# A change to a kernel

A Trainium2 kernel in Tile for eight cores. Each change is traced through the code before it is run; then its result is given, and at the end why.

## The inputs

From the reference program:

~~~python
kernel_name = 'mk_conv_attn_hybrid_d2_conv_nchw128_r4_6133c3'
~~~

The reference program's inputs, by name, type and shape, before any split over the cores:

~~~text
x: bfloat16 [16, 32, 56, 56]
L0_conv_w2: bfloat16 [32, 32, 1, 3]
L0_conv_p6w: bfloat16 [1, 32, 7, 1]
L0_conv_w7: bfloat16 [32, 1, 1, 5]
L0_conv_w8: bfloat16 [32, 1, 5, 5]
L0_conv_p9w: bfloat16 [1, 1, 7, 32]
L1_attn_Wq: bfloat16 [32, 32]
L1_attn_bq: bfloat16 [32]
L1_attn_Wk: bfloat16 [32, 32]
L1_attn_bk: bfloat16 [32]
L1_attn_Wv: bfloat16 [32, 32]
L1_attn_bv: bfloat16 [32]
L1_ffn_router_w: bfloat16 [32, 8]
L1_ffn_router_b: bfloat16 [8]
L1_ffn_expert_w: bfloat16 [8, 32, 32]
L1_ffn_expert_b: bfloat16 [8, 32]
~~~

## The kernel

This version passes the check below. Parts that the changes do not touch are left out, as marked.

~~~python
import ml_dtypes
import numpy as np
import concourse.bass as bass
import concourse.tile as tile
from concourse import mybir
AF = mybir.ActivationFunctionType
ALU = mybir.AluOpType
AX = mybir.AxisListType
BF = mybir.dt.bfloat16
F32 = mybir.dt.float32
I32 = mybir.dt.int32
C = 32
NB = 4
TB = 784
W = 56
R = 14
HALO = 4
PW = 68
XSW = 64
HC = 0.375
T2W = 60
NCH = 7
CN = [128] * 6 + [16]
NWARM = 40
TOP, BURST, KEEP = 850, 5000, 1600
GUARD = 4900.0
def input_shard_spec():
    return {"x": (("core_a", "core_b", "hbm"), None, None, None)}
def _consts():
# ... lines 30 to 58 left out
    for a in parts:
        offs.append((o, o + a.shape[1]))
        o += a.shape[1]
    return np.concatenate(parts, 1).astype(ml_dtypes.bfloat16), offs
def _sel():
    sel = np.zeros((32, 8, 128), np.float32)
    for q in range(4):
        for e in range(8):
            sel[8 * q + e, e, 32 * q:32 * q + 32] = 1.0
    return sel.astype(ml_dtypes.bfloat16)
def kernel(tc, ins, outs):
# ... lines 70 to 75 left out
    V, A, P_, PE, SY = nc.vector, nc.scalar, nc.gpsimd, nc.tensor, nc.sync
    from contextlib import ExitStack
    with ExitStack() as es:
# ... lines 79 to 83 left out
        psU = es.enter_context(tc.psum_pool(name="psU", bufs=1))
        psM = es.enter_context(tc.psum_pool(name="psM", bufs=1))
        def r4(ap, n=4):
            return ap.unsqueeze(1).to_broadcast([ap.shape[0], n, ap.shape[1]])
        def b3(ap):
            return ap.rearrange("p (b f) -> p b f", b=4)
        def bc(ap, n):
            return ap.unsqueeze(2).to_broadcast([ap.shape[0], ap.shape[1], n])
        def r3(ap, n=4):
            return ap.unsqueeze(2).to_broadcast([ap.shape[0], ap.shape[1], n, ap.shape[2]])
        xrs = [sp.tile([128, 22, W], BF, name=f"xr{s}") for s in range(2)]
        xws = [sp.tile([128, XSW, W], BF, name=f"xw{s}") for s in range(2)]
        XG = sp.tile([128, 22, PW], BF, name="XG")
        XS = sp.tile([128, XSW, XSW], BF, name="XS")
        T2 = sp.tile([128, 20, T2W], BF, name="T2")
        tb = sp.tile([128, 896], F32, name="tb")
        sqt = sp.tile([128, 28, 33], F32, name="sqt")
        def load_xr(s, engs):
            for b in (0, 1, 2, 3):
                r0, r1 = max(0, 14 * b - HALO), min(56, 14 * b + R + HALO)
                d0 = r0 - (14 * b - HALO)
                engs[b].dma_start(out=xrs[s][32 * b:32 * b + 32, d0:d0 + (r1 - r0), :], in_=x[s, :, r0:r1, :])
        def load_xw(s, engs):
            for q in range(4):
                v = q % 2
                engs[q].dma_start(out=xws[s][32 * q:32 * q + 32, 4 - 2 * v:60 - 2 * v, :], in_=x[s, :, :, :])
        one = cp.tile([128, 1], F32, name="one")
        V.memset(one[:], 1.0)
        junk = cp.tile([128, 1], F32, name="junk")
        A.activation(junk[:], one[:], AF.Exp)
        load_xr(0, [SY, SY, A, A])
        cst = cp.tile([128, cnp.shape[1]], BF, name="cst")
# ... lines 116 to 118 left out
        w2n = cp.tile([32, 32, 3], BF, name="w2n")
        A.dma_start(out=w2n[:], in_=ins["L0_conv_w2"].rearrange("o c h w -> o c (h w)"))
        wx = cp.tile([128, 7, 7], BF, name="wx")
        P_.memset(wx[:], 0.0)
        wdw = cp.tile([32, 12], BF, name="wdw")
        SY.dma_start(out=wdw[:, 0:5], in_=ins["L0_conv_w7"].rearrange("c o h w -> c (o h w)"))
        SY.dma_start(out=wdw[:, 5:12], in_=ins["L0_conv_p6w"].rearrange("o c k z -> (o c) (k z)"))
        p9 = cp.tile([128, 7, 32], BF, name="p9")
# ... lines 127 to 132 left out
        wqk = cp.tile([32, 64], BF, name="wqk")
        SY.dma_start(out=wqk[:, 0:32], in_=ins["L1_attn_Wq"][:, :])
        SY.dma_start(out=wqk[:, 32:64], in_=ins["L1_attn_Wk"][:, :])
        bqt = cp.tile([1, 32], BF, name="bqt")
        SY.dma_start(out=bqt[:], in_=ins["L1_attn_bq"][:].unsqueeze(0))
        wcat = cp.tile([32, 296], BF, name="wcat")
        bcat = cp.tile([1, 296], BF, name="bcat")
# ... lines 140 to 145 left out
        SEL = cp.tile([32, 8, 128], BF, name="SEL")
# ... lines 147 to 166 left out
        KT = [sp.tile([128, 896], BF, name=f"KT{s}") for s in range(2)]
        KT2 = [sp.tile([32, 2, 64], BF, name=f"KT2{s}") for s in range(2)]
        TTA = [sp.tile([128, 2, 32], BF, name=f"TTA{s}") for s in range(2)]
        TT = [sp.tile([128, 28, 32], BF, name=f"TT{s}") for s in range(2)]
        TR = [sp.tile([128, 28, 32], F32, name=f"TR{s}") for s in range(2)]
        TBB = [sp.tile([128, 896], BF, name=f"TBB{s}") for s in range(2)]
        tlo = sp.tile([128, 896], BF, name="tlo")
        QR = [sp.tile([128, 7, 512], BF, name=f"QR{s}") for s in range(2)]
        QM = [sp.tile([128, 4, 64], BF, name=f"QM{s}") for s in range(2)]
        UB = [sp.tile([128, 896], BF, name=f"UB{s}") for s in range(2)]
# ... lines 177 to 182 left out
        def rsqrt(v, n, pre):
            yi = wk.tile([128, n], I32, name=pre + "yi")
            V.tensor_scalar(yi[:], v.bitcast(I32), -0.5, 1597463007.0, op0=ALU.mult, op1=ALU.add)
            y = yi[:].bitcast(F32)
            a = wk.tile([128, n], F32, name=pre + "ra")
            V.tensor_tensor(a[:], y, y, op=ALU.mult)
            z = wk.tile([128, n], F32, name=pre + "rz")
            V.tensor_tensor(z[:], a[:], v, op=ALU.mult)
            w = wk.tile([128, n], F32, name=pre + "rw")
            V.scalar_tensor_tensor(w[:], z[:], -10.0 / 3.0, z[:], op0=ALU.add, op1=ALU.mult)
            o = wk.tile([128, n], F32, name=pre + "ro")
            V.scalar_tensor_tensor(o[:], w[:], 5.0, y, op0=ALU.add, op1=ALU.mult)
            return o[:]
        class Banks:
            def __init__(self, fast):
                self.fast, self.k, self.t, self.pre = fast, 0, None, []
            def get(self):
                if self.pre:
                    return self.pre.pop(0)
                k = self.k % self.fast if self.fast else 6
                self.k += 1
                if k in (0, 3):
                    self.t = psS.tile([128, 3, 512], F32, name="S3")
                if k < 6:
                    return self.t[:, k % 3, :]
                m = psM.tile([128, 512], F32, name="M")
                return m[:]
        Kc = {}
        load = [0]
        Kc["W2"] = cp.tile([128, 3, 128], BF, name="W2")
        V.memset(Kc["W2"][:], 0.0)
        wz = cp.tile([128, 512], BF, name="wz")
        V.memset(wz[:], 0.0)
        wps = psM.tile([128, 512], F32, name="M")
# ... lines 217 to 219 left out
        def prep_a(bk):
            Kc["CMf"] = CMf = cp.tile([128, 128], F32, name="CMf")
            V.tensor_copy(CMf[:], CM)
        def prep_b(bk):
            w2r = cp.tile([32, 3, 4, 32], BF, name="w2r")
            V.tensor_copy(w2r[:], r3(w2n[:].rearrange("o c j -> o j c")))
            b = bk.get()
            for j in range(3):
                PE.matmul(b[:, 32 * j:32 * j + 32], w2r[:, j, :, :].rearrange("p a b -> p (a b)"), ID[0:32, 0:32],
                          start=True, stop=True)
            W2 = Kc["W2"]
            for q in range(4):
                A.copy(W2[32 * q:32 * q + 32, :, 32 * q:32 * q + 32], b[32 * q:32 * q + 32, 0:96].rearrange("p (j o) -> p j o", j=3))
        def prep_c(bk):
            Kc["IDF"] = IDF = cp.tile([128, 128], F32, name="IDF")
# ... lines 235 to 237 left out
            Kc["wd4"] = wd4 = cp.tile([128, 12], F32, name="wd4")
            V.tensor_copy(wd4[:], b[:, 0:12])
            Kc["W8"] = W8 = cp.tile([128, 9, 32], BF, name="W8")
# ... lines 241 to 243 left out
            Kc["W7"] = W7 = cp.tile([128, 5, 128], BF, name="W7")
            P_.tensor_tensor(W7[:], r4(ID, 5), bc(wd4[:, 0:5], 128), op=ALU.mult)
            sc = -1.0 / (np.sqrt(3136.0) * np.sqrt(224.0))
            pm = cp.tile([128, 7, 32], F32, name="pm")
            V.scalar_tensor_tensor(pm[:], p9[:], float(sc), bc(wd4[:, 5:12], 32), op0=ALU.mult, op1=ALU.mult)
            Kc["PM"] = PM = cp.tile([128, 7, 4, 32], F32, name="PM")
# ... lines 250 to 252 left out
            Kc["CTF"] = CTF = cp.tile([128, 128], F32, name="CTF")
            V.tensor_copy(CTF[:], CTR)
        def prep_d():
            tl = psS.tile([128, 3, 512], F32, name="S3")
            t2 = tl[:, 2, :]
            b0 = tl[:, 0, :]
            PE.matmul(b0[:, 0:296], D4[0:32, :], wcat[:], start=True, stop=False)
            PE.matmul(b0[:, 0:296], E0[0:1, :], bcat[:], start=False, stop=True)
            b1 = tl[:, 1, :]
            PE.matmul(b1[0:32, 0:32], wqk[:, 0:32], DI[0:32, 0:32], start=True, stop=False)
            PE.matmul(b1[0:32, 0:32], bqt[:], E0[0:1, 0:32], start=False, stop=True)
            PE.matmul(b1[0:32, 32:64], wqk[:, 0:32], DI[0:32, 32:64], start=True, stop=True)
            PE.matmul(b1[0:32, 64:128], wqk[:, 32:64], DI[0:32, :], start=True, stop=True)
            qkT = cp.tile([32, 128], F32, name="qkT")
            V.tensor_copy(qkT[:], b1[0:32, 0:128])
            qT4 = cp.tile([32, 128], F32, name="qT4")
            V.tensor_copy(b3(qT4[:]), r4(qkT[:, 0:32]))
            b = t2[:, 0:128]
            PE.matmul(b[:, 0:128], qT4[:], r4(qkT[:, 64:96]), start=True, stop=True)
            Gf = cp.tile([128, 128], F32, name="Gf")
            V.scalar_tensor_tensor(Gf[:], b[:, 0:128], float(1 / np.sqrt(32.0)), GM, op0=ALU.mult, op1=ALU.mult)
            Kc["bmf"] = bmf = cp.tile([128, 4], F32, name="bmf")
            V.tensor_copy(bmf[:], b3(BM)[:, :, 0])
            Kc["GB"] = GB = cp.tile([128, 4, 128], BF, name="GB")
            P_.tensor_tensor(GB[:], r4(Gf[:]), bc(bmf[:], 128), op=ALU.mult)
            qs = cp.tile([32, 33], F32, name="qs")
            V.tensor_scalar(qs[:, 0:32], qkT[:, 32:64], 8.0, None, op0=ALU.mult)
            V.tensor_scalar(qs[:, 32:33], qkT[:, 0:1], float(np.sqrt(2.0)), None, op0=ALU.mult)
            b = t2[:, 128:512]
            PE.matmul(b[0:33, 0:32], qs[:], qkT[:, 96:128], start=True, stop=True)
            bs = cp.tile([33, 32], F32, name="bs")
            V.tensor_copy(bs[:], b[0:33, 0:32])
            V.tensor_tensor(bs[:], bs[:], bs[:], op=ALU.mult)
            PE.matmul(b[0:1, 64:96], Kc["CTF1"][0:33, :], bs[:], start=True, stop=True)
            bsum = cp.tile([1, 2], F32, name="bsum")
            V.tensor_reduce(bsum[:, 0:1], b[0:1, 64:96], axis=AX.X, op=ALU.add)
            flag = cp.tile([1, 1], I32, name="flag")
            V.tensor_scalar(flag[:], bsum[:, 0:1], GUARD, None, op0=ALU.is_gt)
            Kc["flag"] = flag
            wv = cp.tile([128, 32], F32, name="wv")
            rm = cp.tile([128, 1], F32, name="rm")
            V.tensor_reduce(rm[:], b0[:, 0:32], axis=AX.X, op=ALU.add)
            V.tensor_scalar(rm[:], rm[:], 1.0 / 32, None, op0=ALU.mult)
            V.tensor_scalar(wv[:], b0[:, 0:32], rm[:], None, op0=ALU.subtract)
            Kc["Wv"] = Wv = cp.tile([128, 4, 34], BF, name="Wv")
            V.tensor_tensor(Wv[:, :, 0:32], r4(wv[:]), b3(BM), op=ALU.mult)
            V.tensor_copy(Wv[:, :, 32], DEN)
            V.tensor_scalar(Wv[:, :, 33], bmf[:], rm[:], None, op0=ALU.mult)
            Kc["Wr"] = Wr = cp.tile([128, 4, 8], F32, name="Wr")
            wrt = cp.tile([128, 8], F32, name="wrt")
            V.tensor_tensor(wrt[:], b0[:, 32:40], TIE, op=ALU.add)
            V.tensor_tensor(Wr[:], r4(wrt[:]), b3(BM)[:, :, 0:8], op=ALU.mult)
            Kc["Wh"] = Wh = cp.tile([128, 32], BF, name="Wh")
            P_.tensor_copy(Wh[:], Wr[:].rearrange("p a b -> p (a b)"))
            Kc["Wl"] = Wl = cp.tile([128, 32], BF, name="Wl")
            P_.tensor_tensor(Wl[:], Wr[:].rearrange("p a b -> p (a b)"), Wh[:], op=ALU.subtract)
            Kc["WE"] = WE = cp.tile([128, 8, 128], BF, name="WE")
            wec = cp.tile([128, 256], BF, name="wec")
            A.copy(wec[:], b0[:, 40:296])
            P_.tensor_tensor(WE[:].rearrange("p e (a b) -> p e a b", a=4), r3(wec[:].rearrange("p (e c) -> p e c", e=8)),
                             b3(BM).unsqueeze(1).to_broadcast([128, 8, 4, 32]), op=ALU.mult)
        Kc["CTF1"] = one
        ready = set()
        def prologue(s, safe=False):
            first = s == 0 and not safe
            w7 = first
            xr, xw = xrs[s], xws[s]
            if not first and not safe:
                load_xr(s, [SY] * 4)
                load_xw(s, [SY] * 4)
                yield "d", 6
            bk = Banks(7 if first else 0)
            def cpy(o, i, act):
                if first and act:
                    A.copy(o, i)
                else:
                    V.tensor_copy(o, i)
            st = wk.tile([128, 2, 6], F32, name="st")
# ... lines 331 to 333 left out
            mv = wk.tile([128, 2], F32, name="mv")
            V.bn_aggr(mv[:], st[:].rearrange("p a b -> p (a b)"))
            V.scalar_tensor_tensor(mv[:, 1:2], mv[:, 0:1], mv[:, 0:1], mv[:, 1:2], op0=ALU.mult, op1=ALU.add)
            if first:
                prep_a(bk)
            else:
# ... lines 340 to 342 left out
            me = wk.tile([128, 2], F32, name="me")
            V.tensor_copy(me[:], b[:, 0:2])
            nv = wk.tile([128, 1], F32, name="nv")
            V.scalar_tensor_tensor(nv[:], me[:, 0:1], me[:, 0:1], me[:, 1:2], op0=ALU.mult, op1=ALU.subtract)
            vv = wk.tile([128, 1], F32, name="vv")
            V.tensor_scalar(vv[:], nv[:], -1.0, 1e-5, op0=ALU.mult, op1=ALU.add)
            rq = rsqrt(vv[:], 1, "gn")
            rs = wk.tile([128, 1], F32, name="rs")
            V.tensor_scalar(rs[:], rq, HC, None, op0=ALU.mult)
            nb = wk.tile([128, 1], F32, name="nb")
# ... lines 353 to 356 left out
            xg = XG
            if first:
                prep_b(bk)
            W2 = Kc["W2"]
            yield "p", 3
            def stacked(h):
                o, i = XS[64 * h:64 * h + 64, 2:60, 4 - 2 * h:60 - 2 * h], xw[64 * h:64 * h + 64, 2:60, :]
                V.tensor_scalar(o, i, rs[64 * h:64 * h + 64], nb[64 * h:64 * h + 64], op0=ALU.mult, op1=ALU.add)
                P_.memset(XS[64 * h:64 * h + 32, 2:4, :], 0.0)
                P_.memset(XS[64 * h + 32:64 * h + 64, 58:60, :], 0.0)
            GT = wk.tile([124, 7, 4, 128], BF, name="GT")
            xgf = xg[:].rearrange("p r w -> p (r w)")
            for r0 in (0, 2, 4, 6):
# ... lines 370 to 377 left out
                cpy(GT[:, r0:r0 + nr, :, :].rearrange("p r g m -> p (r g m)"), b[0:124, 0:nr * 512], r0 in (2, 6))
                if r0 == 0 and first:
                    prep_c(bk)
                if r0 in (2, 4) and not first:
                    stacked(r0 // 2 - 1)
                load[0] = 512 * nr
                yield "p", 1
            for i, (q0, q1) in enumerate(((0, 7), (7, 14), (14, 20))):
                b = bk.get()
                n = (q1 - q0) * W
                for j in range(3):
                    PE.matmul(b[:, 0:n], W2[:, j, :], xg[:, 1 + q0:1 + q1, 3 + j:3 + j + W], start=j == 0, stop=j == 2)
                (A.copy if first else V.tensor_copy)(T2[:, q0:q1, 2:2 + W], b[:, 0:n].rearrange("p (r w) -> p r w", w=W))
                load[0] = 1176
                yield ("p", 1) if i < 2 else ("P", 1)
            if first:
                stacked(0)
                stacked(1)
            acc = wk.tile([128, 784], F32, name="acc")
            a3 = acc[:].rearrange("p (r w) -> p r w", w=W)
            def side(i):
                for kx in ((0, 1), (2, 3), (4,))[i]:
                    V.scalar_tensor_tensor(a3, T2[:, 3:17, kx:kx + W], Kc["wd4"][:, kx:kx + 1],
                                           xr[:, HALO:HALO + R, :] if kx == 0 else a3, op0=ALU.mult, op1=ALU.add)
            b = bk.get()
            k = 0
            for r in range(7):
                for q in range(4):
                    for z in range(4):
                        PE.matmul(b[32 * z:32 * z + 32, 0:128], GT[:, r, 3, 32 * q:32 * q + 32], GT[:, r, :, 32 * q:32 * q + 32],
                                  start=k == 0, stop=k == 27)
                    k += 1
                if r % 2:
                    if not first:
                        side(r // 2)
                    load[0] = 1024
                    yield ("h", 1) if r == 5 else ("H", 1)
            GG = wk.tile([128, 7, 32], F32, name="GG")
            V.tensor_copy(GG[:, 0:4, :].rearrange("p g a -> p (g a)"), b[:, 0:128])
            V.transpose(GG[:, 4:7, :].rearrange("p g a -> p (g a)"), GG[:, 0:3, :].rearrange("p g a -> p (g a)"))
            W10 = wk.tile([128, 7, 128], BF, name="W10")
            for m0, m1 in ((0, 4), (4, 7)):
                V.tensor_tensor(W10[:, m0:m1].rearrange("p k (a b) -> p k a b", a=4), r3(GG[:, m0:m1, :]), Kc["PM"][:, m0:m1], op=ALU.mult)
            if first:
                prep_d()
                X = psS.tile([128, 3, 512], F32, name="S3")
                Y = psU.tile([128, 512], F32, name="U")
                bk.pre = [X[:, 0, :], X[:, 1, :], X[:, 2, :], Y[:]]
            load[0] = 512
            yield "P", 2
            cens, ys = [None, None], [None, None]
            GS = ((0, 3), (3, 7))
            kf = float(HC * np.sqrt(32.0))
            def conv_t2(h):
                o = oo[h]
                if w7:
                    for kx in range(5):
                        PE.matmul(o, Kc["W7"][:, kx, :], T2[:, 3 + 7 * h:10 + 7 * h, kx:kx + W], start=False, stop=False,
                                  skip_group_check=True)
                        if kx == 2:
                            load[0] = 1176
                            yield "H", 1
                for m in range(7):
                    ky = m if m < 4 else 10 - m
                    PE.matmul(o, W10[:, m, :], T2[:, ky + 7 * h:ky + 7 * h + 7, 2:2 + W], start=False, stop=m == 6,
                              skip_group_check=True)
                    if m == 2 and (not w7 or first):
                        load[0] = 1176
                        yield "h", 1
                    if w7 and not first and m in (0, 3):
                        load[0] = 1176
                        yield ("H" if m == 0 else "h"), 1
                load[0] = 1176
                tbh, TBh = tb[:, 392 * h:392 * h + 392], TBB[s][:, 392 * h:392 * h + 392]
                if w7:
                    V.tensor_tensor(tbh.rearrange("p (r w) -> p r w", w=W), o.rearrange("p (r w) -> p r w", w=W),
                                    xr[:, HALO + 7 * h:HALO + 7 * h + 7, :], op=ALU.add)
                else:
                    V.tensor_tensor(tbh, o, acc[:, 392 * h:392 * h + 392], op=ALU.add)
                P_.tensor_copy(TBh, tbh)
                f0 = 384 if first else 0
                P_.tensor_tensor(tlo[:, 392 * h + f0:392 * h + 392], tbh[:, f0:], TBh[:, f0:], op=ALU.subtract)
                yield ("P" if h == 0 and not first else "p"), 1
            oo = []
            def conv_t8(h):
                o = bk.get()[:, 0:392]
                oo.append(o)
                for k in range(9):
                    for q in range(4):
                        PE.matmul(o[32 * q:32 * q + 32], Kc["W8"][:, k, :],
                                  XS[:, 14 * q + 7 * h + 4 * (k // 3):14 * q + 7 * h + 4 * (k // 3) + 7, 4 * (k % 3):4 * (k % 3) + W],
                                  start=k == 0, stop=False, skip_group_check=True)
                    if k % 3 == 2:
                        load[0] = 1176
                        yield "H", 1
            yield from conv_t8(0)
            if not first:
                yield from conv_t2(0)
                yield from conv_t8(1)
                yield from conv_t2(1)
            def ln_a(gi):
                c0, c1 = GS[gi]
                nt = c1 - c0
                ng = 4 * nt
                b = bk.get()
                load[0] = 256 * nt
                for c in range(c0, c1):
                    bb = b[:, 128 * (c - c0):128 * (c - c0) + 128]
                    if first:
                        PE.matmul(bb, tb[:, 128 * c:128 * c + 128], Kc["CTF"][:, 0:128], start=True, stop=True)
                    else:
                        PE.matmul(bb, TBB[s][:, 128 * c:128 * c + 128], CTR, start=True, stop=False)
                        PE.matmul(bb, tlo[:, 128 * c:128 * c + 128], CTR, start=False, stop=True)
                cen = b[:, 0:128 * nt].rearrange("p (g c) -> p g c", c=32)
                sg = sqt[:, 4 * c0:4 * c1, :]
                if first:
                    A.activation(sg[:, :, 0:32], cen, AF.Square)
                else:
                    V.tensor_copy(TR[s][:, 4 * c0:4 * c1, :], cen)
                    cen = TR[s][:, 4 * c0:4 * c1, :]
                    P_.tensor_tensor(sg[:, :, 0:32], cen, cen, op=ALU.mult)
                cens[gi] = cen
                yield ("p", 1) if gi == 0 else ("d", 2)
            def ln_b(gi):
                c0, c1 = GS[gi]
                ng = 4 * (c1 - c0)
                var = wk.tile([128, ng], F32, name=f"var{gi}")
                V.tensor_reduce(var[:], sqt[:, 4 * c0:4 * c1, :], axis=AX.X, op=ALU.add)
                ys[gi] = y = rsqrt(var[:], ng, f"l{gi}")
                V.scalar_tensor_tensor(TT[s][:, 4 * c0:4 * c1, 1:32], cens[gi][:, :, 1:32], kf, bc(y, 31), op0=ALU.mult, op1=ALU.mult)
                yield "p", 1
            def ln_c(gi):
                c0, c1 = GS[gi]
                bT = bk.get().bitcast(BF)
                tt2 = TT[s][:].rearrange("p g c -> p (g c)")
                for c in range(c0, c1):
                    PE.transpose(bT[:, 128 * (c - c0):128 * (c - c0) + 128], tt2[:, 128 * c:128 * c + 128], ID)
                cpy(KT[s][:, 128 * c0:128 * c1], bT[:, 0:128 * (c1 - c0)], True)
                load[0] = 512
                yield "p", 1
            def ln_d(gi):
                c0, c1 = GS[gi]
                ng = 4 * (c1 - c0)
                ff = wk.tile([128, ng], F32, name=f"ff{gi}")
                V.tensor_scalar(ff[:], ys[gi], kf, 1.0, op0=ALU.mult, op1=ALU.add)
                V.tensor_tensor(TR[s][:, 4 * c0:4 * c1, :], cens[gi], bc(ff[:], 32), op=ALU.mult)
                yield "p", 1
            def query(c):
                b = bk.get()
                n = CN[c]
                for q in range(4):
                    PE.matmul(b[:, q * n:(q + 1) * n], Kc["GB"][:, q, :], KT[s][:, 128 * c:128 * c + n], start=True, stop=True)
                cpy(QR[s][:, c, 0:4 * n], b[:, 0:4 * n], c % 2 == 0)
                ready.add((s, "q", c))
                load[0] = 4 * n
                yield "p", 1
            def d(g):
                for _, w in g:
                    yield "d", w
            if first:
                yield from conv_t2(0)
                yield from ln_a(0)
                yield from ln_b(0)
                yield from ln_c(0)
                yield from query(0)
                bk = Banks(0)
                yield from d(ln_d(0))
                first = False
                yield "split", 0
                yield "p", 1
                yield from query(1)
                yield from conv_t8(1)
                yield from conv_t2(1)
                yield from query(2)
                yield from ln_a(1)
                yield from ln_b(1)
                yield from ln_c(1)
            else:
                yield "p", 2
                yield from ln_a(0)
                yield from ln_a(1)
                yield from d(ln_b(0))
                yield from ln_b(1)
                yield from ln_c(0)
                yield from ln_c(1)
                for c in (0, 1, 2):
                    yield from query(c)
                yield from d(ln_d(0))
            ready.add((s, "k1"))
            for q in range(4):
                V.tensor_copy(KT2[s][:, :, 16 * q:16 * q + 16], r4(KT[s][32 * q:32 * q + 32, 768:784], 2))
            yield from ln_d(1)
            b = bk.get().bitcast(BF)
            PE.transpose(b[:, 0:32], KT2[s][:].rearrange("p a b -> p (a b)"), ID[0:32, 0:32])
            V.tensor_copy(TTA[s][0:64, 0, :], b[0:64, 0:32])
            V.tensor_copy(TTA[s][64:128, 1, :], b[64:128, 0:32])
            ready.add((s, "t"))
            yield "p", 1
            for c in range(3, 7):
                yield from query(c)
            if safe:
                guard(s)
            V.tensor_tensor(QM[s][:], r4(QR[s][:, 6, 0:64]), bc(Kc["bmf"][:], 64), op=ALU.mult)
            ready.add((s, "m"))
            yield "d", 1
        def guard(s):
            bk = Banks(0)
            for c in range(7):
                n = CN[c]
                mx = wk.tile([128, 4, 8], F32, name="mx")
                for b in range(4):
                    for kq in range(4):
                        for hh, (k0, k1) in enumerate(((0, 512), (512, 784))):
                            t = bk.get()
                            PE.matmul(t[0:n, 0:k1 - k0], QR[s][32 * kq:32 * kq + 32, c, b * n:(b + 1) * n],
                                      KT[s][32 * kq:32 * kq + 32, k0:k1], start=True, stop=True)
                            V.tensor_reduce(mx[0:n, b, 2 * kq + hh:2 * kq + hh + 1], t[0:n, 0:k1 - k0], axis=AX.X, op=ALU.max)
                m4 = wk.tile([128, 4], F32, name="m4")
                V.tensor_reduce(m4[0:n], mx[0:n], axis=AX.X, op=ALU.max)
                ml = wk.tile([128, 4, 128], BF, name="ml")
                V.tensor_tensor(ml[0:n], r4(E0[0:n, :]), bc(m4[0:n], 128), op=ALU.mult)
                t = bk.get()
                for b in range(4):
                    PE.matmul(t[:, b * n:(b + 1) * n], ml[0:n, b, :], ID[0:n, 0:n], start=True, stop=True)
                V.tensor_tensor(QR[s][:, c, 0:4 * n], QR[s][:, c, 0:4 * n], t[:, 0:4 * n], op=ALU.subtract)
        class Fill:
            def __init__(self):
                self.q = []
            def add(self, g, wait=1):
                self.q.append([g, "p", wait])
            def step(self, out=False):
                load[0] = 0
                pe = False
                act = self.q[0:4]
                for st in act:
                    st[2] = max(0, st[2] - 1)
                held = any(st[1] in "hH" for st in act)
                for st in act:
                    if st[1] == "end" or st[2] > 0 or (out and st[1] not in "PH"):
                        continue
                    if st[1] in "pPhH":
                        if pe or (st[1] in "pP" and held):
                            continue
                        pe = True
                    try:
                        st[1], st[2] = next(st[0])
                    except StopIteration:
                        st[1] = "end"
                    held = held or st[1] in "hH"
                self.q = [st for st in self.q if st[1] != "end"]
            def drain(self):
                while self.q:
                    self.step()
        class Attention:
            def __init__(self, fill):
                self.fill, self.units, self.U, self.open, self.cnt = fill, [], {}, set(), {}
            def add(self, s, hooks):
                def ks(c):
                    return [("k", c, kt) for kt in range(24)]
                def t(c):
                    return [("t", c, None)]
                def pairs(bl):
                    return [dict(s=s, bl=bl[i:i + 3], hooks=hooks) for i in range(0, len(bl), 3)]
                k0, k1, k2, k3, k5 = [ks(c) for c in (0, 1, 2, 3, 5)]
                bl = k0[:12] + k1[:12] + k2[:12] + k3[:12] + k0[12:] + t(0) + k1[12:] + k2[12:] + t(1) + k3[12:] + t(2) + ks(4)
                us = pairs(bl) + [dict(s=s, six=0, hooks=hooks), dict(s=s, six=1, hooks=hooks)] + pairs(k5)
                us[0]["first"] = True
                for u in us:
                    u["needs"] = nd = set()
                    if "six" in u:
                        nd |= {(s, "m"), (s, "k1"), (s, "t")}
                    for ty, c, kt in u.get("bl", []):
                        nd |= {(s, "t"), (s, "q", 2 * c), (s, "q", 2 * c + 1)} if ty == "t" else {(s, "q", c)} | ({(s, "k1")} if kt >= 12 else set())
                cnt = {}
                for u in us:
                    u["out"] = u.get("six") == 1
                    for ty, c, kt in u.get("bl", []):
                        for cc in ((2 * c, 2 * c + 1) if ty == "t" else (c,)):
                            cnt[cc] = cnt.get(cc, 0) + 1
                            u["out"] = u["out"] or cnt[cc] == 25
                for i in range(0, len(us), 12):
                    for u in us[i:i + 3]:
                        u["renew"] = True
                self.units += us
            def qk(self, u):
                s = u["s"]
                u["S"] = S = psS.tile([128, 3, 512], F32, name="S3")
                if self.fill is not None and self.fill.q:
                    n = BURST if u is self.units[0] else (KEEP if u.get("renew") else TOP) - load[0]
                    while n >= 64:
                        k = min(n, 512)
                        PE.matmul(S[:, 0, 0:k], wz[:, 0:128], wz[:, 0:k], start=True, stop=True)
                        n -= k
                if "six" not in u:
                    for j, (ty, c, kt) in enumerate(u["bl"]):
                        if ty == "t":
                            for z in range(2):
                                PE.matmul(S[64 * z:64 * z + 64, j, :], KT2[s][:, z, :], QR[s][0:32, 2 * c + z, :], start=True, stop=True)
                        else:
                            i, q = kt // 4, kt % 4
                            PE.matmul(S[:, j, :], KT[s][32 * q:32 * q + 32, 128 * i:128 * i + 128], QR[s][32 * q:32 * q + 32, c, :],
                                      start=True, stop=True)
# ... lines 680 to 685 left out
            def act(self, u):
                u["P"] = Pt = pp.tile([128, 3, 512], BF, name="P3")
                S = u.pop("S")
                if "six" not in u:
                    m = len(u["bl"])
                    A.activation(Pt[:, 0:m], S[:, 0:m], AF.Exp)
                elif u["six"] == 0:
                    A.activation(Pt[:], S[:], AF.Exp)
                else:
                    A.activation(Pt[0:64, 0, 0:64], S[0:64, 0, 0:64], AF.Exp)
            def pv(self, u):
                s, Pt = u["s"], u["P"]
                if "first" in u:
                    self.U[s] = psU.tile([128, 512], F32, name="U")
                def mm(lhsT, mov, c, n, start, last):
                    U = self.U[s]
                    for q in range(4):
                        PE.matmul(U[32 * q:32 * q + 32, c % 4 * 128:c % 4 * 128 + n], lhsT, mov(q),
                                  start=start, stop=last, skip_group_check=True)
                done = []
                if "six" not in u:
                    for j, (ty, c, kt) in enumerate(u["bl"]):
                        mov = lambda q: Pt[:, j, 128 * q:128 * q + 128]
                        if ty == "t":
# ... lines 710 to 712 left out
                        for cc, lhsT in parts:
                            grp = (s, cc // 4)
                            st = grp not in self.open
                            self.open.add(grp)
                            self.cnt[s, cc] = self.cnt.get((s, cc), 0) + 1
                            full = self.cnt[s, cc] == 25
                            mm(lhsT, mov, cc, 128, st, full)
                            if full:
                                V.tensor_copy(UB[s][:, 128 * cc:128 * (cc + 1)], self.U[s][:, 128 * (cc % 4):128 * (cc % 4 + 1)])
                                done.append(cc)
                elif u["six"] == 0:
                    for kt in range(24):
# ... lines 725 to 727 left out
                else:
                    mm(TTA[s][0:64, 0, :], lambda q: Pt[0:64, 0, 16 * q:16 * q + 16], 6, 16, False, True)
                    V.tensor_copy(UB[s][:, 768:784], self.U[s][:, 256:272])
                    done.append(6)
                for c in done:
                    if c in u["hooks"]:
                        u["hooks"][c]()
            def run(self):
                us, n = self.units, len(self.units)
                def qk(u):
                    while self.fill is not None and not u["needs"] <= ready:
                        self.fill.step()
                    self.qk(u)
                for u in us[0:2]:
                    qk(u)
                    self.act(u)
                for i, u in enumerate(us):
                    nx = us[i + 2] if i + 2 < n else None
                    if nx is not None:
                        qk(nx)
                    self.pv(u)
                    if self.fill is not None:
                        self.fill.step(i + 1 < n and us[i + 1]["out"])
                    if nx is not None:
                        self.act(nx)
        gdr = [nc.dram_tensor(f"gates{i}", [32, 384], BF) for i in range(3)]
        fn = [0]
        def route(lg, ng):
            m1 = wk.tile([128, 12], F32, name="m1", bufs=3)[:, 0:ng]
            V.tensor_reduce(m1, lg, axis=AX.X, op=ALU.max)
            d1 = wk.tile([128, 12, 8], F32, name="d1", bufs=3)[:, 0:ng]
            V.tensor_tensor(d1, lg, bc(m1, 8), op=ALU.subtract)
            d2 = wk.tile([128, 12, 8], F32, name="d2", bufs=3)[:, 0:ng]
            V.tensor_scalar(d2, d1, 0.0, -1e30, op0=ALU.is_ge, op1=ALU.mult)
            V.tensor_tensor(d2, d2, d1, op=ALU.add)
            m2 = wk.tile([128, 12], F32, name="m2", bufs=3)[:, 0:ng]
            V.tensor_reduce(m2, d2, axis=AX.X, op=ALU.max)
            V.tensor_tensor(d2, d1, bc(m2, 8), op=ALU.is_ge)
            yield "d", 1
            ee = wk.tile([128, 12, 8], F32, name="ee", bufs=3)[:, 0:ng]
            A.activation(ee, d1, AF.Exp)
            yield "d", 2
            V.tensor_tensor(ee, ee, d2, op=ALU.mult)
            sm = wk.tile([128, 12], F32, name="sm", bufs=3)[:, 0:ng]
            V.tensor_reduce(sm, ee, axis=AX.X, op=ALU.add)
            V.reciprocal(sm, sm)
            gt = wk.tile([128, 12, 8], BF, name="gt", bufs=3)[:, 0:ng]
            V.tensor_tensor(gt, ee, bc(sm, 8), op=ALU.mult)
            return gt.rearrange("p g e -> p (g e)")
        def ffn_hidden(s, c0, c1, ob, dq):
            k2 = fn[0] % 3
            fn[0] += 1
            nt = c1 - c0
# ... lines 781 to 790 left out
            rd = wk.tile([128, 12], F32, name="rd", bufs=3)[:, 0:ng]
            V.reciprocal(rd, bv[:, :, 32])
            cen = wk.tile([128, 12, 32], F32, name="hcen", bufs=3)[:, 0:ng]
            V.tensor_tensor(cen, bv[:, :, 0:32], bc(rd, 32), op=ALU.mult)
            mn = wk.tile([128, 12], F32, name="mn", bufs=3)[:, 0:ng]
            V.tensor_tensor(mn, bv[:, :, 33], rd, op=ALU.mult)
            P_.tensor_tensor(cen, cen, TR[s][:, 4 * c0:4 * c1, :], op=ALU.add)
            sg = fsq[k2][:, 0:ng, :]
            P_.tensor_tensor(sg[:, :, 0:32], cen, cen, op=ALU.mult)
            TNb = wk.tile([128, 12, 32], BF, name="hTN", bufs=3)[:, 0:ng]
            P_.tensor_tensor(TNb, cen, bc(mn, 32), op=ALU.add)
            yield "d", 2
            var = wk.tile([128, 12], F32, name="hvar", bufs=3)[:, 0:ng]
            V.tensor_reduce(var, sg, axis=AX.X, op=ALU.add)
            y = rsqrt(var, ng, f"h{nt}")
            UF = wk.tile([128, 12, 32], F32, name="UF", bufs=3)[:, 0:ng]
            V.scalar_tensor_tensor(UF, cen, float(HC * np.sqrt(32.0)), bc(y, 32), op0=ALU.mult, op1=ALU.mult)
            uh, ul = UH[k2][:, 0:ng, :], UL[k2][:, 0:ng, :]
            P_.tensor_copy(uh[:, :, 1:32], UF[:, :, 1:32])
            P_.tensor_tensor(ul[:, :, 1:32], UF[:, :, 1:32], uh[:, :, 1:32], op=ALU.subtract)
            yield "p", 3
            b = bk.get().bitcast(BF)
            for i, u in enumerate((uh, ul)):
                u2 = u.rearrange("p g c -> p (g c)")
                for d in range(nt):
                    PE.transpose(b[:, 128 * (nt * i + d):128 * (nt * i + d) + 128], u2[:, 128 * d:128 * d + 128], ID)
            UT2 = wk.tile([128, 768], BF, name="UT2", bufs=3)
            V.tensor_copy(UT2[:, 0:256 * nt], b[:, 0:256 * nt])
            load[0] = 256 * nt
            yield "p", 1
            b = bk.get()
            for d in range(nt):
                h_, l_ = UT2[:, 128 * d:128 * d + 128], UT2[:, 128 * (nt + d):128 * (nt + d) + 128]
                PE.matmul(b[:, 32 * d:32 * d + 32], h_, Wh[:], start=True, stop=False)
                PE.matmul(b[:, 32 * d:32 * d + 32], h_, Wl[:], start=False, stop=False)
                PE.matmul(b[:, 32 * d:32 * d + 32], l_, Wh[:], start=False, stop=True)
            lgs = wk.tile([128, 12, 8], F32, name="lgs", bufs=3)[:, 0:ng]
            V.tensor_copy(lgs.rearrange("p g e -> p (g e)"), b[:, 0:32 * nt])
            gt2 = yield from route(lgs, ng)
            yield "p", 1
            b = bk.get().bitcast(BF)
            for d in range(nt):
                PE.transpose(b[0:32, 128 * d:128 * d + 128], gt2[:, 32 * d:32 * d + 32], ID)
            gT = wk.tile([32, 384], BF, name="gT", bufs=3)
            V.tensor_copy(gT[:, 0:128 * nt], b[0:32, 0:128 * nt])
            gd = gdr[k2]
            dq.dma_start(out=gd[:, 0:128 * nt], in_=gT[:, 0:128 * nt])
            Z = wk.tile([128, 8, 384], BF, name="Zh", bufs=2)
            for q in range(4):
                dq.dma_start(out=Z[32 * q:32 * q + 32, :, 0:nn],
                             in_=gd[8 * q:8 * q + 8, 0:nn].unsqueeze(0).to_broadcast([32, 8, nn]))
            yield "d", 6
            for h in range(2):
                V.tensor_tensor(Z[:, 4 * h:4 * h + 4, 0:nn], Z[:, 4 * h:4 * h + 4, 0:nn], r4(UT2[:, 0:nn]), op=ALU.mult)
                yield ("d", 1) if h == 0 else ("P" if nt > 1 else "p", 2)
            b = bk.get()
            bo = b[:, 0:nn]
            PE.matmul(bo, AVG, TBB[s][:, 128 * c0:128 * c0 + nn], start=True, stop=False)
            for d in range(nt):
                n = CN[c0 + d]
                PE.matmul(b[:, 128 * d:128 * d + n], TNb[0:n, 4 * d:4 * d + 4, :].rearrange("p q c -> p (q c)"), ID[0:n, 0:n],
                          start=False, stop=False)
            for e in range(8):
                if nt > 1 and e in (1, 4):
                    load[0] = 3 * nn
                    yield ("H", 1) if e == 1 else ("h", 1)
                PE.matmul(bo, WE[:, e, :], Z[:, e, 0:nn], start=False, stop=e == 7)
            load[0] = 1200
            V.tensor_copy(ob, b[:, 0:nn])
            yield "d", 1
        def ffn(s, c0, c1, ob, tail=False):
            bk = Banks(6 if tail else 0)
            nt = c1 - c0
            ng = 4 * nt
            pre = "f"
            Wv, Wr, WE, IDF = Kc["Wv"], Kc["Wr"], Kc["WE"], Kc["IDF"]
            def wt(shape, dt, nm):
                t = wk.tile([128] + [4 * a if i == 0 else a for i, a in enumerate(shape)], dt, name="f" + nm)
                return t[:, 0:ng]
# ... lines 870 to 876 left out
            rd = wk.tile([128, ng], F32, name=f"rd{nt}", bufs=2)
# ... lines 878 to 880 left out
            mn = wk.tile([128, ng], F32, name=f"mn{nt}", bufs=2)
# ... lines 882 to 884 left out
            var = wk.tile([128, ng], F32, name=f"fvar{nt}", bufs=2)
# ... lines 886 to 889 left out
            UT = FU[:, 0:ng, :]
# ... lines 891 to 893 left out
            UTF = wk.tile([128, 128], F32, name="UTF")
            UTT = wk.tile([128, 128], BF, name="UTT")
# ... lines 896 to 914 left out
            gT = wk.tile([32, 128], BF, name="gTt")
# ... lines 916 to 918 left out
            for d in range(nt):
                n = CN[c0 + d]
                Z = wk.tile([128, 8, 128], BF, name="Z", bufs=2)
# ... lines 922 to 927 left out
                    yield "d", 1
                b = bk.get()
                PE.matmul(b[:, 0:n], TNb[0:n, 4 * d:4 * d + 4, :].rearrange("p q c -> p (q c)"), ID[0:n, 0:n], start=True, stop=False)
                PE.matmul(b[:, 0:n], AVG, TBB[s][:, 128 * (c0 + d):128 * (c0 + d) + n], start=False, stop=False)
                for e in range(8):
                    PE.matmul(b[:, 0:n], WE[:, e, :], Z[:, e, 0:n], start=False, stop=e == 7)
                V.tensor_copy(ob[:, col:col + n], b[:, 0:n])
                col += n
                yield "d", 1
        outv = out.rearrange("(r s) c h w -> s r c (h w)", s=2)
        def store(s, rb, t0, n, eng):
            for q in range(4):
                dst = outv[s, :, :, TB * q + t0:TB * q + t0 + n].rearrange("r c t -> c r t")
                eng.dma_start(out=dst, in_=rb[32 * q:32 * q + 32, :, :])
        fsq = [sp.tile([128, 12, 33], F32, name=f"fsq{i}") for i in range(3)]
        FU = sp.tile([128, 4, 32], F32, name="FU")
        UH = [sp.tile([128, 12, 32], BF, name=f"UH{i}") for i in range(3)]
        UL = [sp.tile([128, 12, 32], BF, name=f"UL{i}") for i in range(3)]
        for i in range(3):
            P_.memset(fsq[i][:, :, 32], 32e-5)
            P_.memset(UH[i][:, :, 0], 1.0)
            P_.memset(UL[i][:, :, 0], 0.0)
        P_.memset(FU[:, :, 0], 1.0)
        obs = {"0a": sp.tile([128, 384], BF, name="ob0a"), "0b": sp.tile([128, 400], BF, name="ob0b"),
               "1a": sp.tile([128, 384], BF, name="ob1a"), "1b": sp.tile([128, 256], BF, name="ob1b"),
               "1c": sp.tile([128, 144], BF, name="ob1c")}
        def job(s, c0, c1, nm, o0, tail=False, q=None):
            n = sum(CN[c0:c1])
            if tail:
                yield from ffn(s, c0, c1, obs[nm][:, o0:o0 + n], tail)
            else:
                yield from ffn_hidden(s, c0, c1, obs[nm][:, o0:o0 + n], q or SY)
        pro0 = prologue(0)
        while next(pro0)[0] != "split":
            pass
        fill = Fill()
        pro1 = prologue(1)
        fill.add(pro0)
        fill.add(pro1)
        rbs = {nm: sp.tile([128, 8, obs[nm].shape[1]], BF, name="rb" + nm) for nm in obs}
        with tc.collective(replica_groups=[list(range(8))], shared_outs=[rbs[nm][:] for nm in obs], sems=len(obs)) as cc:
            recv = dict(zip(obs, cc.sems))
            def post(nm):
                cc.remote_dma_broadcast_einops(rbs[nm][:], obs[nm][:], remote_sem=recv[nm], repeat="R p f -> S p R f")
            def last(nm):
                yield "d", 3
                post(nm)
                yield "d", 1
            def seq(*gs):
                for g in gs:
                    yield from g
            at = Attention(fill)
            at.add(0, {2: lambda: fill.add(seq(job(0, 0, 3, "0a", 0), last("0a"))), 6: lambda: fill.add(job(0, 6, 7, "0b", 384)),
                       5: lambda: fill.add(seq(job(0, 3, 6, "0b", 0), last("0b")))})
            at.add(1, {2: lambda: fill.add(seq(job(1, 0, 3, "1a", 0), last("1a"))), 3: lambda: fill.add(job(1, 3, 4, "1b", 0)),
                       4: lambda: fill.add(seq(job(1, 4, 5, "1b", 128), last("1b"))), 6: lambda: fill.add(job(1, 6, 7, "1c", 128))})
            with tc.manual_schedule(engines={mybir.EngineType.PE, mybir.EngineType.Activation, mybir.EngineType.DVE, mybir.EngineType.Pool}):
                at.run()
            with tc.high_priority(offset=2000):
                for _ in job(1, 5, 6, "1c", 0, True):
                    pass
            fill.drain()
            post("1c")
            for nm in obs:
                cc.wait_inc(recv[nm], 16, acquire=[rbs[nm][:]])
        for nm, (s, t0, n) in {"0a": (0, 0, 384), "0b": (0, 384, 400), "1a": (1, 0, 384), "1b": (1, 384, 256), "1c": (1, 640, 144)}.items():
            store(s, rbs[nm], t0, n, SY)
        flag = nc.values_load(Kc["flag"][0:1, 0:1], engines=[mybir.EngineType.PE, mybir.EngineType.DVE, mybir.EngineType.Activation,
                                                            mybir.EngineType.Pool],
                              min_val=0, max_val=1, skip_runtime_bounds_check_because="is_gt gives 0 or 1")
        with tc.If(flag > 0, preferred_fallthrough_block=False):
            for s in range(2):
                load_xr(s, [P_] * 4)
                load_xw(s, [P_] * 4)
                for _ in prologue(s, True):
# ... lines 1003 to 1010 left out
                for c0, c1, nm, o0, fin in jobs:
                    for _ in job(s, c0, c1, nm, o0, q=P_):
                        pass
                    if fin is not None:
                        rb = rbs[nm]
                        with tc.collective(replica_groups=[list(range(8))], shared_outs=[rb[:]], sems=1) as cc:
# ... lines 1017 to 1020 left out
~~~

## The check

Each version is built for the chip and then run in the instruction-level simulator with its race detector on. The run must end, and the outputs must be finite and agree with the reference within bounds. A version can fail by a data race, a semaphore race, a deadlock, NaN or inf, wrong values, a read of memory that it has not written, or a refusal by the build. The simulator fills memory that was never written with NaN and refuses most reads of bytes that still belong to an earlier tile. Tile gives a tile its slot at its first write; tiles of one tag take their slots in the order in which the code first writes them, while other ready work may be reordered; a deadlock over slots is found when the kernel is built.

## Change 1, to the kernel above

~~~diff
--- before.py
+++ after.py
@@ -422,7 +422,8 @@
                 prep_d()
                 X = psS.tile([128, 3, 512], F32, name="S3")
                 Y = psU.tile([128, 512], F32, name="U")
-                bk.pre = [X[:, 0, :], X[:, 1, :], X[:, 2, :], Y[:]]
+                Mt = psM.tile([128, 512], F32, name="M")
+                bk.pre = [X[:, 0, :], X[:, 1, :], Mt[:], X[:, 2, :], Y[:], X[:, 0, :]]
             load[0] = 512
             yield "P", 2
             cens, ys = [None, None], [None, None]
@@ -457,7 +458,7 @@
                 P_.tensor_copy(TBh, tbh)
                 f0 = 384 if first else 0
                 P_.tensor_tensor(tlo[:, 392 * h + f0:392 * h + 392], tbh[:, f0:], TBh[:, f0:], op=ALU.subtract)
-                yield ("P" if h == 0 and not first else "p"), 1
+                yield "p", 1
             oo = []
             def conv_t8(h):
                 o = bk.get()[:, 0:392]
@@ -471,10 +472,6 @@
                         load[0] = 1176
                         yield "H", 1
             yield from conv_t8(0)
-            if not first:
-                yield from conv_t2(0)
-                yield from conv_t8(1)
-                yield from conv_t2(1)
             def ln_a(gi):
                 c0, c1 = GS[gi]
                 nt = c1 - c0
@@ -497,7 +494,7 @@
                     cen = TR[s][:, 4 * c0:4 * c1, :]
                     P_.tensor_tensor(sg[:, :, 0:32], cen, cen, op=ALU.mult)
                 cens[gi] = cen
-                yield ("p", 1) if gi == 0 else ("d", 2)
+                yield ("d", 2) if gi == 0 or w7 else ("p", 1)
             def ln_b(gi):
                 c0, c1 = GS[gi]
                 ng = 4 * (c1 - c0)
@@ -537,31 +534,35 @@
             if first:
                 yield from conv_t2(0)
                 yield from ln_a(0)
+                yield from conv_t8(1)
                 yield from ln_b(0)
                 yield from ln_c(0)
                 yield from query(0)
+                yield from query(1)
                 bk = Banks(0)
                 yield from d(ln_d(0))
                 first = False
                 yield "split", 0
-                yield "p", 1
-                yield from query(1)
-                yield from conv_t8(1)
+                yield "H", 1
                 yield from conv_t2(1)
+                yield from ln_a(1)
                 yield from query(2)
-                yield from ln_a(1)
                 yield from ln_b(1)
                 yield from ln_c(1)
             else:
-                yield "p", 2
+                yield from conv_t2(0)
                 yield from ln_a(0)
+                for _ in ln_b(0):
+                    yield "P", 1
+                yield from conv_t8(1)
+                yield from conv_t2(1)
+                yield from ln_c(0)
+                yield from query(0)
                 yield from ln_a(1)
-                yield from d(ln_b(0))
+                yield from query(1)
                 yield from ln_b(1)
-                yield from ln_c(0)
+                yield from query(2)
                 yield from ln_c(1)
-                for c in (0, 1, 2):
-                    yield from query(c)
                 yield from d(ln_d(0))
             ready.add((s, "k1"))
             for q in range(4):
@@ -639,7 +640,7 @@
                 def pairs(bl):
                     return [dict(s=s, bl=bl[i:i + 3], hooks=hooks) for i in range(0, len(bl), 3)]
                 k0, k1, k2, k3, k5 = [ks(c) for c in (0, 1, 2, 3, 5)]
-                bl = k0[:12] + k1[:12] + k2[:12] + k3[:12] + k0[12:] + t(0) + k1[12:] + k2[12:] + t(1) + k3[12:] + t(2) + ks(4)
+                bl = k0[:12] + k1[:12] + k2[:12] + k0[12:] + t(0) + k1[12:] + k2[12:] + t(1) + k3 + t(2) + ks(4)
                 us = pairs(bl) + [dict(s=s, six=0, hooks=hooks), dict(s=s, six=1, hooks=hooks)] + pairs(k5)
                 us[0]["first"] = True
                 for u in us:
@@ -827,7 +828,7 @@
             lgs = wk.tile([128, 12, 8], F32, name="lgs", bufs=3)[:, 0:ng]
             V.tensor_copy(lgs.rearrange("p g e -> p (g e)"), b[:, 0:32 * nt])
             gt2 = yield from route(lgs, ng)
-            yield "p", 1
+            yield "p", 2
             b = bk.get().bitcast(BF)
             for d in range(nt):
                 PE.transpose(b[0:32, 128 * d:128 * d + 128], gt2[:, 32 * d:32 * d + 32], ID)
@@ -962,7 +963,7 @@
             pass
         fill = Fill()
         pro1 = prologue(1)
-        fill.add(pro0)
+        fill.q.append([pro0, "H", 1])
         fill.add(pro1)
         rbs = {nm: sp.tile([128, 8, obs[nm].shape[1]], BF, name="rb" + nm) for nm in obs}
         with tc.collective(replica_groups=[list(range(8))], shared_outs=[rbs[nm][:] for nm in obs], sems=len(obs)) as cc:
~~~

### Trace

1. The hunks in order.
   - After `prep_d()`: adds `Mt` (pool psM, tag "M", one bank). `bk.pre` grows from four entries to six, with X[:, 0] listed twice.
   - `conv_t2`: its last yield is always "p".
   - The `if not first` block of three conv calls after `conv_t8(0)` goes. It reappears spread out in the later else branch.
   - `ln_a`: yields ("d", 2) for gi 0 or w7, else ("p", 1).
   - First branch: `conv_t8(1)` and `query(1)` move ahead of "split". After it come `yield "H", 1`, `conv_t2(1)`, `ln_a(1)`, `query(2)`, `ln_b(1)`, `ln_c(1)`.
   - Else branch: convolutions, layer norm and queries are interleaved in a new order.
   - `bl`: the two halves of k3 are joined after t(1).
   - Router: "p", 1 becomes "p", 2.
   - Fill: pro0 enters with state "H".

2. Does the six-entry list match the gets? In order, while `first` holds: `conv_t8(0)` takes X0, `ln_a(0)` X1, `conv_t8(1)` Mt, `ln_c(0)` X2, `query(0)` Y, `query(1)` X0. That is six, and then `bk = Banks(0)`. X0 is reused after `conv_t2(0)` has read `oo[0]` into `tb`, and both are the same tile, so the write after read is tracked. X1 is live from `ln_a(0)` through `ln_d(0)`, since `cens[0]` is the PSUM view; nothing else takes X1. Shapes fit: a query writes 4*128 = 512 fp32, one bank, and the convolution writes 392.

3. Who holds bank M when Mt is first written? Earlier M tiles are `wps` and the k = 6 get of Banks(7). Each transpose-stage bank (`GT`) is copied out at once by `cpy`, and the gram bank is read by `V.tensor_copy(GG...)` before `prep_d`. All accessors of the earlier tiles precede Mt in the code, so its slot comes free without needing anything later. Some gets sit in lines left out (prep_c), but their banks are used before this point.

4. Mt is open from `conv_t8(1)` to the `V.tensor_tensor(tbh..., o...)` of `conv_t2(1)`, across "split". Can another M tile be first written in that window, which would close a cycle on the in-order PE? Between `query(1)` and "split" only `ln_d(0)` runs, with no get. In `run`, units 0 and 1 need only ("q", 0), already in `ready`; `qk` takes S3 tiles, not M. Their two S3 slots need the `prep_d` tile and X released, and every reader of those precedes "split".

5. Fill by hand. pro0 starts as [pro0, "H", 1].
   - The first trip resumes after "split", reaches `yield "H", 1` and emits nothing.
   - The second emits kx 0..2 and yields "H".
   - The third emits kx 3, 4 and m = 0 and yields "H".
   - The fourth emits m 1..3 and yields "h", because w7 is true and first is false.
   - The fifth emits m 4..6 and the vector read, then yields "p".

   pro1 is "p" all this time: `if pe or (st[1] in "pP" and held): continue` skips it. A call with `out` true would only skip pro0's "h", and held stays true. Hooks add jobs much later. The window of step 4 is therefore closed to other M tiles.

6. `ln_a(1)` of pro0 yields ("d", 2) and its successor is now `query(2)`, a PE step run in state "d", which the gate does not cover. Could pro1 have an accumulation open in M then? The sixth trip emits `ln_a(1)` and sets `pe`. On the seventh pro0 waits, and pro1 takes its first step, which only issues loads and yields "d", 6. On the eighth `query(2)` runs while pro1 still waits. No M tile is open. `ln_a(1)` itself copied `cen` to TR in its own step. This closes by the wait of 6.

7. Shared scratch. `tlo[:, 384:392]` comes from `conv_t2(0)` with f0 = 384, while `first` was true; h = 1 runs after `first = False`, so f0 = 0 and 392:784 is written. `ln_a(1)` reads chunks 3 to 6, from 384 on. The tail beyond 784 has its initialisation in lines left out, and the diff does not alter it. `T2`, `W10`, `tb` and `sqt` are overwritten by pro1 only in steps after pro0's `conv_t2(1)`, `ln_a(1)` and `ln_b(1)`: pro1 begins computing about six trips after its loads, by which time pro0 has passed `ln_b(1)`. `XS` is read by pro0's `conv_t8(1)` before "split", after both `stacked` calls, so pro1's `stacked` comes after.

8. Else branch, bank M only. `conv_t8(0)` and `conv_t2(0)` run under H/h, ending "p". `ln_a(0)` takes M and copies it to TR in one step, then "d", 2; the next code is `ln_b(0)`, which has no PE work, then "P". `conv_t8(1)` and `conv_t2(1)` open and close M under H/h. `ln_c(0)`, `query(0)`, `ln_a(1)` (yield "p" since w7 is false), `query(1)`, `ln_b(1)`, `query(2)`, `ln_c(1)` all start from "p". Chunks 0 to 2 need columns 0..384 and h = 0 gives 392. Queries 0 to 2 follow `ln_c(0)`. `oo` is appended before each `conv_t2(h)`. The safe prologue takes the same branch serially.

9. The new `bl`: 12*3 + 12 + 1 + 12 + 12 + 1 + 24 + 1 + 24 = 123 = 41 units of three, as before the change. Group (s, 0) opens with k0 and must end before t(2) opens (s, 1), because t(2) touches chunks 4 and 5 and its start clears the bank's bits, as the Trainium skill's PSUM page states. c0 ends at t(0), c1 with k1[12:], c2 at t(1), c3 with k3 at count 25: all before t(2). c3's first write is now t(1) with start false; its columns' bits were cleared by the group's first matmul, so it overwrites. Needs follow the list, and pro0 adds "k1", "t" and the queries, so the waiting loop ends.

10. Hooks: c2 now fires at unit 25 rather than 29, c3 still at about 33. `UB` 0..2 are copied by then. The extra trip in the router shifts all hidden jobs equally. Zh has two buffers. Jobs for c3, c4 and c6 of s = 1 start about 33, 41 and 43, and the third's first DVE use of Zh comes at least six trips after its DMA, past the first job's last matmul. The DMA is on SY, outside the manual engines, and can wait. Part of ffn_hidden is left out and its lines are unchanged.

11. Weighing: no step reached a failure. The riskiest new access is Mt held across "split" with psM's single bank; it is closed by the "H" start of pro0 together with the `held` test in `step`. The remaining doubt is a slot ordering among the deeper jobs. The forecast is a pass.

Verdict before the run: it passes the check (chance of passing: 85 in 100).

### Result

The version passed the check.

## Why change 1 passed

A near version read memory that it had not written, or went out of bounds:

~~~text
concourse.bass_interp.WorkerFailure: Worker process crashed during simulation: 1 (exit code 1), 2 (exit code 1), 3 (exit code 1), 4 (exit code 1), 5 (exit code 1), 6 (exit code 1), 7 (exit code 1), 8 (exit code 1)
Worker 1 raised RuntimeError: Attempt to read data for sbuf tensor KT0_191 (id: 27) accessed memory that's uninitialized
(The other workers' errors are in this exception's `raised`, and on stderr.)
~~~

From that version to this one:

~~~diff
--- before.py
+++ after.py
@@ -546,10 +546,8 @@
                 yield "H", 1
                 yield from conv_t2(1)
+                yield from ln_a(1)
                 yield from query(2)
-                yield from query(3)
-                yield from ln_a(1)
                 yield from ln_b(1)
                 yield from ln_c(1)
-                more = range(4, 7)
             else:
                 yield from conv_t2(0)
@@ -565,8 +563,6 @@
                 yield from ln_b(1)
                 yield from query(2)
-                yield from query(3)
                 yield from ln_c(1)
                 yield from d(ln_d(0))
-                more = range(4, 7)
             ready.add((s, "k1"))
             for q in range(4):
@@ -579,5 +575,5 @@
             ready.add((s, "t"))
             yield "p", 1
-            for c in more:
+            for c in range(3, 7):
                 yield from query(c)
             if safe:
@@ -645,5 +641,5 @@
                     return [dict(s=s, bl=bl[i:i + 3], hooks=hooks) for i in range(0, len(bl), 3)]
                 k0, k1, k2, k3, k5 = [ks(c) for c in (0, 1, 2, 3, 5)]
-                bl = k0[:12] + k1[:12] + k2[:12] + k3[:12] + k0[12:] + t(0) + k1[12:] + k2[12:] + t(1) + k3[12:] + t(2) + ks(4)
+                bl = k0[:12] + k1[:12] + k2[:12] + k0[12:] + t(0) + k1[12:] + k2[12:] + t(1) + k3 + t(2) + ks(4)
                 us = pairs(bl) + [dict(s=s, six=0, hooks=hooks), dict(s=s, six=1, hooks=hooks)] + pairs(k5)
                 us[0]["first"] = True
~~~

A query reads the K columns of its own chunk: `KT[s][:, 128 * c:128 * c + n]`. `GS = ((0, 3), (3, 7))`, so `ln_c(0)` writes columns 0 to 384 and `ln_c(1)` columns 384 to 896. Queries 0 to 2 may therefore follow `ln_c(0)`, but query 3 needs columns 384 to 512, which in the printed code only `ln_c(1)` writes.

The near version ran `query(3)` directly after `query(2)`, ahead of `ln_c(1)`, in both branches, and then continued with `range(4, 7)`. Its message reports an uninitialized read of `KT0_191`, the K tile of s = 0. The reader is the `query(3)` of the first branch, which pro0 runs: it is the only printed read of unwritten columns of that tile ahead of `ln_c(1)`, since the units with kt below 12 read only columns 0 to 384. No semaphore helps here: the generator emits the read before any write exists to depend on. This rule comes from the code and the message.

This version stops at `query(2)` before `ln_c(1)` and leaves the others to `for c in range(3, 7)`, which both branches reach after `ln_c(1)`.

The new six-entry `bk.pre` holds as well: six gets consume it before `bk = Banks(0)`. The "H" state of pro0 keeps pro1 off bank M until `conv_t2(1)` has read `Mt`.

On a chip. No chip run of this version is shown, and a pass in the simulator leaves that open.

The trace in hindsight. The forecast was right. Steps 2 to 6 decided it, closing the life of `Mt`, and step 9 closed the new unit order. The near version's hazard was met only in part: step 8 sets "Queries 0 to 2 follow `ln_c(0)`" for the else branch and step 2's order shows it for queries 0 and 1 of the first branch, but no step checks that queries 3 to 6 follow `ln_c(1)`. The slot count of psS in step 4, the tail of step 7 and part of step 10 rested on left-out lines or estimates; psM's single slot is printed as `bufs=1`. The pass settles the doubt over slot ordering.

To carry over. When generator steps that produce and consume slices of one tile are reordered, match each consumer's column range to the producer that writes it, in every branch.
